# A change to a kernel

A Trainium2 kernel in Tile for eight cores. Each change is traced through the code before it is run; then its result is given, and at the end why.

## The inputs

From the reference program:

~~~python
kernel_name = 'mk_cond_seq_d1_seqx_r2_a9e13e'
_drawn_inputs = setup_float32
def setup_float32(seed: int=0):
    np.random.seed(seed)
    _w = jnp.asarray
    def _rec_inputs():
        import jax
        import jax.numpy as jnp
        _rk = jax.random.key(0)
        x = 7.22e-05 + 1 * jax.random.normal(jax.random.fold_in(_rk, 1), (2, 2048, 512), jnp.float32)
        _lenS = 2048 - jax.random.randint(jax.random.fold_in(_rk, 7), (2,), 0, max(1, 2048 // 4) + 1, jnp.int32)
        _lenS2 = 2048 - jax.random.randint(jax.random.fold_in(_rk, 8), (2,), 0, max(1, 2048 // 4) + 1, jnp.int32)
        cond_1024 = 0.0061147 + 1.02565 * jax.random.normal(jax.random.fold_in(_rk, 11), (2, 512), jnp.float32)
        return (x, cond_1024)
    x, cond_1024 = _rec_inputs()
    def _L0_cond_setup():
        import jax, jax.numpy as jnp
        import numpy as np
        DIM = 512
        FF_MULT = 2
        EPS = 1e-06
        def _ln(x):
            mu = jnp.mean(x, axis=-1, keepdims=True)
            var = jnp.mean(jnp.square(x - mu), axis=-1, keepdims=True)
            return (x - mu) * jax.lax.rsqrt(var + EPS)
        key = jax.random.key(0)
        ks = jax.random.split(key, 12)
        b, n, d = (4, 1024, DIM)
        h = FF_MULT * d
        s = lambda fan_in: 1.0 / np.sqrt(fan_in)
        return {'x': jax.random.normal(ks[0], (b, n, d), jnp.float32), 't': jax.random.normal(ks[1], (b, d), jnp.float32), 'ada_w': jax.random.normal(ks[2], (d, 6 * d), jnp.float32) * s(d), 'ada_b': jnp.zeros((6 * d,), jnp.float32), 'ssm_w1': jax.random.normal(ks[3], (d, d), jnp.float32) * s(d), 'ssm_b1': jnp.zeros((d,), jnp.float32), 'ssm_w2': jax.random.normal(ks[4], (d, d), jnp.float32) * s(d), 'ssm_b2': jnp.zeros((d,), jnp.float32), 'ff_w1': jax.random.normal(ks[5], (d, h), jnp.float32) * s(d), 'ff_b1': jnp.zeros((h,), jnp.float32), 'ff_w2': jax.random.normal(ks[6], (h, d), jnp.float32) * s(h), 'ff_b2': jnp.zeros((d,), jnp.float32)}
    _L0_cond_all = _L0_cond_setup()
    _L0_cond_in = {k: v for k, v in _L0_cond_all.items() if k in ('ada_w', 'ada_b', 'ssm_w1', 'ssm_b1', 'ssm_w2', 'ssm_b2', 'ff_w1', 'ff_b1', 'ff_w2', 'ff_b2')}
    del _L0_cond_all
    return {'x': x, 'cond_1024': cond_1024, 'L0_cond_ada_w': _L0_cond_in['ada_w'], 'L0_cond_ada_b': _L0_cond_in['ada_b'], 'L0_cond_ssm_w1': _L0_cond_in['ssm_w1'], 'L0_cond_ssm_b1': _L0_cond_in['ssm_b1'], 'L0_cond_ssm_w2': _L0_cond_in['ssm_w2'], 'L0_cond_ssm_b2': _L0_cond_in['ssm_b2'], 'L0_cond_ff_w1': _L0_cond_in['ff_w1'], 'L0_cond_ff_b1': _L0_cond_in['ff_b1'], 'L0_cond_ff_w2': _L0_cond_in['ff_w2'], 'L0_cond_ff_b2': _L0_cond_in['ff_b2']}
def setup_float32(seed=0):
    import zlib
    import numpy as np
    out = dict(_drawn_inputs(seed))
    spreads = {'L0_cond_ada_b': (0.0, 0.1),
     'L0_cond_ssm_b1': (0.0, 0.1),
     'L0_cond_ssm_b2': (0.0, 0.1),
     'L0_cond_ff_b1': (0.0, 0.1),
     'L0_cond_ff_b2': (0.0, 0.1)}
    factors = {}
    for name, (base, spread) in spreads.items():
        noise = np.random.default_rng([zlib.crc32(name.encode()), seed]).standard_normal(out[name].shape)
        drawn = base * np.exp(spread * noise) if base else spread * noise
        out[name] = jnp.asarray(drawn.astype(out[name].dtype))
    for name, factor in factors.items():
        out[name] = (out[name] * factor).astype(out[name].dtype)
    return out
def setup_inputs():
    return {k: jnp.asarray(v).astype(jnp.bfloat16) for k, v in setup_float32(0).items()}
~~~

## The kernel

This version passes the check below.

~~~python
import concourse.bass as bass
import concourse.tile as tile
from concourse import mybir
from concourse.libnrt import (
    PhysicalAddress,
    get_dma_mask_from_physical,
    logical_to_physical_core_id,
)
from concourse.masks import make_identity
BF = mybir.dt.bfloat16
F32 = mybir.dt.float32
ALU = mybir.AluOpType
ACTF = mybir.ActivationFunctionType
ENG = mybir.EngineType
MESH = ("core_a", "core_b", "hbm")
P = 128
D = 512
NCH = 4
EPS = 1e-6
NPIECE = 6
NB = 40
def input_shard_spec():
    return {
        "x": ("core_a", ("core_b", "hbm"), None),
        "L0_cond_ada_w": (None, MESH),
    }
def kernel(tc: tile.TileContext, ins: dict, outs: list) -> None:
    nc = tc.nc
    x = ins["x"]
    out = outs[0].rearrange("b s d -> (b s) d")
    xin = x.rearrange("b (c p) d -> p (b c) d", p=P)
    NA = ins["L0_cond_ada_w"].shape[1]
    with (
        tc.sbuf_pool(name="w", bufs=1) as wp,
        tc.sbuf_pool(name="work", bufs=4) as wk,
        tc.psum_pool(name="ptr", bufs=2) as ptr,
        tc.psum_pool(name="ph", bufs=4) as php,
        tc.psum_pool(name="po", bufs=2) as pop,
    ):
        tT = wp.tile([P, 2, 4], BF, name="tT")
        adaw = wp.tile([P, 4, NA], BF, name="adaw")
        rows = wp.tile([NB, P], BF, name="rows")
        xs = wp.tile([P, NCH, D], BF, name="xs")
        w1 = wp.tile([P, 4, D], BF, name="w1")
        w2 = wp.tile([P, 4, D], BF, name="w2")
        f1 = wp.tile([P, 4, 2 * D], BF, name="f1")
        f2 = wp.tile([P, 8, D], BF, name="f2")
        b2B = wp.tile([P, D], BF, name="b2B")
        embs = wp.tile([P, 8, 3], F32, name="embs")
        embc = wp.tile([P, 8, 3], F32, name="embc")
        recv = wp.tile([P, 8, NCH, D], BF, name="recv")
        ob = wp.tile([P, NCH, D], BF, name="ob")
        dum = wp.tile([P, 256], BF, name="dum")
        ident = wp.tile([P, P], BF, name="ident")
        plus1 = wp.tile([P, NB], F32, name="plus1")
        gtab = wp.tile([1, 1], F32, name="gtab")
        nhalf = wp.tile([P, 1], F32, name="nhalf")
        with (
            tc.collective(
                replica_groups=[list(range(8))],
                shared_outs=[embc[:], recv[:]],
                sems=2 + 2 * NPIECE,
            ) as cc,
            tc.manual_schedule(
                engines={ENG.PE, ENG.DVE, ENG.Activation, ENG.Pool, ENG.SP}
            ),
        ):
            nc.vector.memset(dum[:], 0.0)
            nc.sync.dma_start(
                out=tT[:], in_=ins["cond_1024"].rearrange("b (p k) -> p b k", k=4)
            )
            nc.scalar.dma_start(out=xs[:, 0, :], in_=xin[:, 0, :])
            nc.sync.dma_start(
                out=adaw[:],
                in_=ins["L0_cond_ada_w"].rearrange("(p k) n -> p k n", k=4),
            )
            nc.vector.memset(gtab[:], 0.0)
            nc.scalar.activation(gtab[:], gtab[:], ACTF.Gelu)
            def row_load(name, lo, hi):
                nc.sync.dma_start(
                    out=rows[lo:hi, :], in_=ins[name].rearrange("(r p) -> r p", p=P)
                )
            row_load("L0_cond_ada_b", 0, 24)
            nc.sync.dma_start(out=xs[:, 1, :], in_=xin[:, 1, :])
            nc.sync.dma_start(out=xs[:, 2:4, :], in_=xin[:, 2:4, :])
            row_load("L0_cond_ssm_b1", 24, 28)
            row_load("L0_cond_ff_b1", 28, 36)
            row_load("L0_cond_ssm_b2", 36, 40)
            w1v = ins["L0_cond_ssm_w1"].rearrange("(k p) n -> p k n", p=P)
            nc.sync.dma_start(out=w1[:, 0:2, :], in_=w1v[:, 0:2, :])
            make_identity(nc, ident[:])
            nc.vector.memset(nhalf[:], -0.5)
            nc.vector.memset(plus1[:], 0.0)
            nc.vector.memset(plus1[:, 4:8], 1.0)
            nc.vector.memset(plus1[:, 16:20], 1.0)
            ps = php.tile([P, D], F32, name="ps", tag="h")
            pdum = ps[:, 0:256]
            pe2 = ps[:, 256:262].rearrange("p (m b) -> p m b", b=2)
            def dummies(n):
                for _ in range(n):
                    nc.tensor.matmul(pdum, dum[:, 0:P], dum[:], start=True, stop=True)
            mus = {}
            rss = {}
            def rstd(key, var):
                rs = wp.tile([P, 1], F32, name=f"rs{key}")
                ve = wp.tile([P, 1], F32, name=f"ve{key}")
                nc.gpsimd.tensor_scalar(ve[:], var, EPS, None, ALU.add)
                nc.gpsimd.tensor_tensor(rs[:], ve[:], nhalf[:], ALU.pow)
                rss[key] = rs[:]
            th = wp.tile([P, 2, 4], F32, name="th")
            nc.scalar.activation(th[:], tT[:], ACTF.Tanh, scale=0.5)
            st2 = wp.tile([P, 4, 2], BF, name="st2")
            nc.vector.scalar_tensor_tensor(
                st2[:].rearrange("p k b -> p b k"), th[:], 1.0, tT[:], ALU.add, ALU.mult
            )
            sts = {"a0": wk.tile([P, 6], F32, name="st", tag="st")}
            nc.vector.bn_stats(sts["a0"][:], xs[:, 0, :])
            mv0 = wp.tile([P, 2], F32, name="mv0")
            nc.vector.bn_aggr(mv0[:], sts["a0"][:])
            rstd("a0", mv0[:, 1:2])
            dummies(17)
            for m in range(3):
                for k in range(4):
                    nc.tensor.matmul(
                        pe2[:, m, :],
                        adaw[:, k, m * P : (m + 1) * P],
                        st2[:, k, :],
                        start=(k == 0),
                        stop=(k == 3),
                    )
            em = nc.vector.tensor_scalar(
                embs[:].rearrange("p (b s) m -> p b s m", b=2),
                pe2.rearrange("p m b -> p b m")
                .unsqueeze(2)
                .to_broadcast([P, 2, 4, 3]),
                0.5,
                None,
                ALU.mult,
            )
            inc = cc.remote_dma_broadcast_einops(
                embc[:], embs[:], remote_sem=cc.sems[0], rearrange="R P S F -> S P R F"
            )
            cc.wait_inc(cc.sems[0], inc, acquire=[embc[:]])
            def late_load(dst, src):
                d = nc.sync.dma_start(out=dst, in_=src)
                tc.add_manual_dep(
                    d.ins,
                    em.ins.name,
                    mybir.DependencyInfo(
                        mybir.DependencyClass.Sync, mybir.DependencyReason.DATA
                    ),
                    reason="the exchange goes first on the DMA queues",
                )
            late_load(w1[:, 2:4, :], w1v[:, 2:4, :])
            late_load(w2[:], ins["L0_cond_ssm_w2"].rearrange("(k p) n -> p k n", p=P))
            late_load(f1[:], ins["L0_cond_ff_w1"].rearrange("(k p) n -> p k n", p=P))
            late_load(f2[:], ins["L0_cond_ff_w2"].rearrange("(k p) n -> p k n", p=P))
            late_load(b2B[:], ins["L0_cond_ff_b2"][:].partition_broadcast(P))
            def bn_dve(key, src):
                sts[key] = wk.tile([P, 6], F32, name="st", tag="st")
                nc.vector.bn_stats(sts[key][:], src)
            def aggr_dve(key, finish=True):
                mv = wp.tile([P, 2], F32, name=f"mv{key}")
                nc.vector.bn_aggr(mv[:], sts[key][:])
                mus[key] = mv[:, 0:1]
                if finish:
                    rstd(key, mv[:, 1:2])
                return mv[:, 1:2]
            junk = wp.tile([P, D], BF, name="junk")
            def stats_act(key, src):
                sm = wp.tile([P, 1], F32, name=f"sm{key}")
                mu = wp.tile([P, 1], F32, name=f"mu{key}")
                nb = wp.tile([P, 1], F32, name=f"nb{key}")
                va = wp.tile([P, 1], F32, name=f"va{key}")
                nc.scalar.activation(junk[:], src, ACTF.Identity, accum_out=sm[:])
                nc.scalar.activation(nb[:], sm[:], ACTF.Copy, scale=-(D**-1.5))
                nc.scalar.activation(mu[:], sm[:], ACTF.Copy, scale=1.0 / D)
                nc.scalar.activation(
                    junk[:], src, ACTF.Square, bias=nb[:], scale=D**-0.5, accum_out=va[:]
                )
                mus[key] = mu[:]
                return va[:]
            def ln_norm(key, dst, src):
                nc.vector.tensor_scalar(
                    dst, src, mus[key], rss[key], ALU.subtract, ALU.mult
                )
            xh = wp.tile([P, NCH, D], BF, name="xh")
            nT = wp.tile([P, 4, D], BF, name="nT")
            x2h = wp.tile([P, NCH, D], BF, name="x2h")
            n2T = wp.tile([P, 4, D], BF, name="n2T")
            bcol = wp.tile([P, NB], F32, name="bcol")
            cols = wp.tile([P, 6, 4], F32, name="cols")
            def transposes(src, c0, n, parts):
                trs = {}
                for (pool, tag), js in parts:
                    tr = pool.tile([P, len(js), n * P], BF, name="tr", tag=tag)
                    for i in range(n):
                        for a, j in enumerate(js):
                            nc.tensor.transpose(
                                tr[:, a, i * P : (i + 1) * P],
                                src[:, c0 + i, j * P : (j + 1) * P],
                                ident[:],
                            )
                            trs[j] = tr[:, a, :]
                return trs
            def modulate_dve(trs, dst, c0, n, v, js):
                for j in js:
                    nc.vector.tensor_scalar(
                        dst[:, j, c0 * P : (c0 + n) * P],
                        trs[j],
                        cols[:, v + 1, j : j + 1],
                        cols[:, v, j : j + 1],
                        ALU.mult,
                        ALU.add,
                    )
            def modulate_act(trs, dst, c0, n, v, js):
                for j in js:
                    nc.scalar.activation(
                        dst[:, j, c0 * P : (c0 + n) * P],
                        trs[j],
                        ACTF.Identity,
                        bias=cols[:, v, j : j + 1],
                        scale=cols[:, v + 1, j : j + 1],
                    )
            TR, OO, HH = (ptr, "tr"), (pop, "o"), (php, "h")
            mus["a0"] = mv0[:, 0:1]
            bn_dve("a1", xs[:, 1, :])
            ln_norm("a0", xh[:, 0, :], xs[:, 0, :])
            aggr_dve("a1")
            dummies(5)
            prow = php.tile([P, NB], BF, name="prow", tag="h")
            nc.tensor.transpose(prow[:], rows[:], ident[0:NB, 0:NB])
            nc.vector.tensor_tensor(bcol[:], prow[:], plus1[:], ALU.add)
            bn_dve("a2", xs[:, 2, :])
            var2 = aggr_dve("a2", False)
            var3 = stats_act("a3", xs[:, 3, :])
            dummies(1)
            tr0 = transposes(xh, 0, 1, ((TR, (0, 1, 2)), (OO, (3,))))
            dummies(9)
            nc.vector.tensor_tensor(
                cols[:],
                embc[:].rearrange("p r m -> p (r m)").rearrange("p (v j) -> p v j", j=4),
                bcol[:, 0:24].rearrange("p (v j) -> p v j", j=4),
                ALU.add,
            )
            ln_norm("a1", xh[:, 1, :], xs[:, 1, :])
            tr1 = transposes(xh, 1, 1, ((TR, (0, 1, 2)), (HH, (3,))))
            gcol = wp.tile([P, 2, 4], BF, name="gcol")
            gbcol = wp.tile([P, 1, 4], BF, name="gbcol")
            nc.gpsimd.tensor_copy(gcol[:], cols[:, 2:6:3, :])
            nc.gpsimd.tensor_tensor(
                gbcol[:, 0, :], cols[:, 2, :], bcol[:, 36:40], ALU.mult
            )
            rstd("a2", var2)
            rstd("a3", var3)
            modulate_act(tr0, nT, 0, 1, 0, (3,))
            modulate_dve(tr0, nT, 0, 1, 0, (0, 1, 2))
            modulate_dve(tr1, nT, 1, 1, 0, (0, 1, 2))
            def row_bcast(col, g, pool, tag):
                pg = pool.tile([P, D], F32, name="pg", tag=tag)
                for j in range(4):
                    nc.tensor.matmul(
                        pg[:, j * P : (j + 1) * P],
                        col[:, g, j : j + 1].to_broadcast([P, P]),
                        ident[:],
                        start=True,
                        stop=True,
                    )
                return pg
            gB = wp.tile([P, 2, D], BF, name="gB")
            gb = wp.tile([P, 2, D], BF, name="gb")
            hT = wp.tile([P, 4, D], BF, name="hT")
            def mm1(c0, n, jo):
                ph = php.tile([P, 256], F32, name="ph", tag="h")
                for k in range(4):
                    nc.tensor.matmul(
                        ph[:, 0 : n * P],
                        w1[:, k, jo * P : (jo + 1) * P],
                        nT[:, k, c0 * P : (c0 + n) * P],
                        start=(k == 0),
                        stop=(k == 3),
                    )
                nc.scalar.activation(
                    hT[:, jo, c0 * P : (c0 + n) * P],
                    ph[:, 0 : n * P],
                    ACTF.Gelu,
                    bias=bcol[:, 24 + jo : 25 + jo],
                )
            xr = wp.tile([P, NCH, D], BF, name="xr")
            def resid1(c):
                nc.gpsimd.tensor_tensor(xr[:, c, :], xs[:, c, :], gb[:, 0, :], ALU.add)
            w2g = wp.tile([P, 4, D], BF, name="w2g")
            def gate1(eng, k):
                eng.tensor_tensor(w2g[:, k, :], w2[:, k, :], gB[:, 0, :], ALU.mult)
            pgA = row_bcast(gcol, 0, *OO)
            nc.scalar.copy(gB[:, 0, :], pgA[:])
            modulate_act(tr1, nT, 1, 1, 0, (3,))
            pgB = row_bcast(gbcol, 0, *OO)
            for jo in range(2):
                mm1(0, 1, jo)
            nc.scalar.copy(gb[:, 0, :], pgB[:])
            for jo in range(2, 4):
                mm1(0, 1, jo)
            resid1(0)
            resid1(1)
            ln_norm("a2", xh[:, 2, :], xs[:, 2, :])
            for k in range(4):
                gate1(nc.vector, k)
            for jo in range(4):
                mm1(1, 1, jo)
            ln_norm("a3", xh[:, 3, :], xs[:, 3, :])
            x1 = wp.tile([P, NCH, D], BF, name="x1")
            x1r = wp.tile([P, NCH, D], BF, name="x1r")
            f2g = wp.tile([P, 8, D], BF, name="f2g")
            def mm2(c):
                po = pop.tile([P, D], F32, name="po", tag="o")
                for k in range(4):
                    nc.tensor.matmul(
                        po[:],
                        hT[:, k, c * P : (c + 1) * P],
                        w2g[:, k, :],
                        start=(k == 0),
                        stop=(k == 3),
                    )
                return po
            def add1(c, po):
                nc.vector.tensor_tensor(x1[:, c, :], po[:], xr[:, c, :], ALU.add)
            def norm2(c):
                ln_norm(f"b{c}", x2h[:, c, :], x1[:, c, :])
            def bn2(c):
                bn_dve(f"b{c}", x1[:, c, :])
            def aggr2(c):
                aggr_dve(f"b{c}")
            def trans2(c):
                trs = transposes(x2h, c, 1, ((TR, (0, 1, 2, 3)),))
                modulate_dve(trs, n2T, c, 1, 3, (0, 1, 2, 3))
            def gate2(eng, k):
                eng.tensor_tensor(f2g[:, k, :], f2[:, k, :], gB[:, 1, :], ALU.mult)
            gT = wp.tile([P, 8, D], BF, name="gT")
            def ff1(c):
                for jo in range(8):
                    ph = php.tile([P, 256], F32, name="ph", tag="h")
                    for k in range(4):
                        nc.tensor.matmul(
                            ph[:, 0:P],
                            f1[:, k, jo * P : (jo + 1) * P],
                            n2T[:, k, c * P : (c + 1) * P],
                            start=(k == 0),
                            stop=(k == 3),
                        )
                    nc.scalar.activation(
                        gT[:, jo, c * P : (c + 1) * P],
                        ph[:, 0:P],
                        ACTF.Gelu_apprx_tanh,
                        bias=bcol[:, 28 + jo : 29 + jo],
                    )
            def ff2(c, a, b, before=None, middle=None):
                po = pop.tile([P, D], F32, name="po", tag="o")
                for k in range(8):
                    nc.tensor.matmul(
                        po[:, 0 : b - a],
                        gT[:, k, c * P : (c + 1) * P],
                        f2g[:, k, a:b],
                        start=(k == 0),
                        stop=(k == 7),
                    )
                    if k == 1 and middle is not None:
                        trans2(middle)
                if before:
                    before(c)
                nc.vector.tensor_tensor(
                    ob[:, c, a:b], po[:, 0 : b - a], x1r[:, c, a:b], ALU.add
                )
            def resid2(c):
                nc.vector.tensor_tensor(x1r[:, c, :], x1[:, c, :], gb[:, 1, :], ALU.add)
            po0 = mm2(0)
            trh = transposes(xh, 2, 2, ((TR, (0, 1)), (TR, (2, 3))))
            po1 = mm2(1)
            add1(0, po0)
            modulate_dve(trh, nT, 2, 2, 0, (0, 1))
            modulate_act(trh, nT, 2, 2, 0, (2, 3))
            bn2(0)
            aggr2(0)
            resid1(2)
            add1(1, po1)
            bn2(1)
            pgC = row_bcast(gcol, 1, *HH)
            for jo in range(4):
                mm1(2, 2, jo)
            nc.scalar.copy(gB[:, 1, :], pgC[:])
            nc.scalar.activation(gtab[:], gtab[:], ACTF.Gelu_apprx_tanh)
            norm2(0)
            aggr2(1)
            resid1(3)
            trans2(0)
            po2 = mm2(2)
            norm2(1)
            po3 = mm2(3)
            add1(2, po2)
            ff1(0)
            for k in (7, 6, 5):
                gate2(nc.gpsimd, k)
            nc.gpsimd.tensor_tensor(gb[:, 1, :], gB[:, 1, :], b2B[:], ALU.mult)
            for k in range(5):
                gate2(nc.vector, k)
            add1(3, po3)
            trans2(1)
            bn2(2)
            aggr2(2)
            ff2(0, 0, D, resid2)
            ff1(1)
            norm2(2)
            bn2(3)
            aggr2(3)
            norm2(3)
            ff2(1, 0, D, resid2, 2)
            ff1(2)
            ff2(2, 0, 256, resid2, 3)
            ff2(2, 256, D)
            ff1(3)
            ff2(3, 0, 256, resid2)
            ff2(3, 256, D)
            orow = out.rearrange("(r c p) d -> c p r d", r=8, p=P)
            pieces = [(0, 0, D), (1, 0, D)]
            pieces += [(c, a, a + 256) for c in (2, 3) for a in (0, 256)]
            def mask_of(arm, rank, root):
                me = logical_to_physical_core_id(
                    arm.logical - arm.logical % 8 + rank, arm.node_id_4, trn_type="TRN2"
                )
                return get_dma_mask_from_physical(me, root)
            for arm in tc.SwitchCoreId([ENG.Pool, ENG.SP], n=256):
                rank = arm.logical % 8
                root = logical_to_physical_core_id(
                    arm.logical - rank, arm.node_id_4, trn_type="TRN2"
                )
                if rank == 0:
                    cc.wait_entry_barrier(synchronizes=[recv[:, 1:8, :, :]])
                    for i, (c, a, b) in enumerate(pieces):
                        nc.sync.dma_start(out=orow[c, :, 0, a:b], in_=ob[:, c, a:b])
                        for s, lo, hi in ((1 + 2 * i, 1, 4), (2 + 2 * i, 4, 8)):
                            n = sum(
                                bin(mask_of(arm, r, root)).count("1")
                                for r in range(lo, hi)
                            )
                            cc.wait_inc(cc.sems[s], n, acquire=[recv[:, lo:hi, c, a:b]])
                            nc.sync.dma_start(
                                out=orow[c, :, lo:hi, a:b], in_=recv[:, lo:hi, c, a:b]
                            )
                else:
                    pa = PhysicalAddress.from_phys(root)
                    mask = mask_of(arm, rank, root)
                    for i, (c, a, b) in enumerate(pieces):
                        cc.remote_dma(
                            recv[:, rank, c, a:b],
                            ob[:, c, a:b],
                            remote_sem=cc.sems[1 + 2 * i if rank < 4 else 2 + 2 * i],
                            local_sem=cc.sems[1 + 2 * NPIECE],
                            pid=pa.pnc,
                            routing_id=pa.rid,
                            dma_engine_mask=mask,
                        )
                    cc.wait_inc(
                        cc.sems[1 + 2 * NPIECE],
                        NPIECE * bin(mask).count("1"),
                        acquire_for_writing=[ob[:]],
                        block_collective=True,
                    )
~~~

## The check

Each version is built for the chip and then run in the instruction-level simulator with its race detector on. The run must end, and the outputs must be finite and agree with the reference within bounds. A version can fail by a data race, a semaphore race, a deadlock, NaN or inf, wrong values, a read of memory that it has not written, or a refusal by the build. The simulator fills memory that was never written with NaN and refuses most reads of bytes that still belong to an earlier tile. Tile gives a tile its slot at its first write; tiles of one tag take their slots in the order in which the code first writes them, while other ready work may be reordered; a deadlock over slots is found when the kernel is built.

## Change 1, to the kernel above

~~~diff
--- before.py
+++ after.py
@@ -18,7 +18,7 @@
 NCH = 4
 EPS = 1e-6
 NPIECE = 6
-NB = 40
+NB = 36
 def input_shard_spec():
     return {
         "x": ("core_a", ("core_b", "hbm"), None),
@@ -45,7 +45,8 @@
         w2 = wp.tile([P, 4, D], BF, name="w2")
         f1 = wp.tile([P, 4, 2 * D], BF, name="f1")
         f2 = wp.tile([P, 8, D], BF, name="f2")
-        b2B = wp.tile([P, D], BF, name="b2B")
+        b2B = wp.tile([P, 2, D], BF, name="b2B")
+        w1s = wp.tile([P, 4, D], BF, name="w1s")
         embs = wp.tile([P, 8, 3], F32, name="embs")
         embc = wp.tile([P, 8, 3], F32, name="embc")
         recv = wp.tile([P, 8, NCH, D], BF, name="recv")
@@ -69,11 +70,12 @@
             nc.sync.dma_start(
                 out=tT[:], in_=ins["cond_1024"].rearrange("b (p k) -> p b k", k=4)
             )
-            nc.scalar.dma_start(out=xs[:, 0, :], in_=xin[:, 0, :])
-            nc.sync.dma_start(
+            nc.scalar.dma_start(
                 out=adaw[:],
                 in_=ins["L0_cond_ada_w"].rearrange("(p k) n -> p k n", k=4),
             )
+            nc.sync.dma_start(out=xs[:, 0, :], in_=xin[:, 0, :])
+            nc.sync.dma_start(out=xs[:, 1, :], in_=xin[:, 1, :])
             nc.vector.memset(gtab[:], 0.0)
             nc.scalar.activation(gtab[:], gtab[:], ACTF.Gelu)
             def row_load(name, lo, hi):
@@ -81,11 +83,9 @@
                     out=rows[lo:hi, :], in_=ins[name].rearrange("(r p) -> r p", p=P)
                 )
             row_load("L0_cond_ada_b", 0, 24)
-            nc.sync.dma_start(out=xs[:, 1, :], in_=xin[:, 1, :])
-            nc.sync.dma_start(out=xs[:, 2:4, :], in_=xin[:, 2:4, :])
             row_load("L0_cond_ssm_b1", 24, 28)
             row_load("L0_cond_ff_b1", 28, 36)
-            row_load("L0_cond_ssm_b2", 36, 40)
+            nc.sync.dma_start(out=xs[:, 2, :], in_=xin[:, 2, :])
             w1v = ins["L0_cond_ssm_w1"].rearrange("(k p) n -> p k n", p=P)
             nc.sync.dma_start(out=w1[:, 0:2, :], in_=w1v[:, 0:2, :])
             make_identity(nc, ident[:])
@@ -103,9 +103,9 @@
             rss = {}
             def rstd(key, var):
                 rs = wp.tile([P, 1], F32, name=f"rs{key}")
-                ve = wp.tile([P, 1], F32, name=f"ve{key}")
-                nc.gpsimd.tensor_scalar(ve[:], var, EPS, None, ALU.add)
-                nc.gpsimd.tensor_tensor(rs[:], ve[:], nhalf[:], ALU.pow)
+                nc.gpsimd.scalar_tensor_tensor(
+                    rs[:], var, EPS, nhalf[:], ALU.add, ALU.pow
+                )
                 rss[key] = rs[:]
             th = wp.tile([P, 2, 4], F32, name="th")
             nc.scalar.activation(th[:], tT[:], ACTF.Tanh, scale=0.5)
@@ -113,22 +113,20 @@
             nc.vector.scalar_tensor_tensor(
                 st2[:].rearrange("p k b -> p b k"), th[:], 1.0, tT[:], ALU.add, ALU.mult
             )
-            sts = {"a0": wk.tile([P, 6], F32, name="st", tag="st")}
-            nc.vector.bn_stats(sts["a0"][:], xs[:, 0, :])
-            mv0 = wp.tile([P, 2], F32, name="mv0")
-            nc.vector.bn_aggr(mv0[:], sts["a0"][:])
-            rstd("a0", mv0[:, 1:2])
-            dummies(17)
+            sts = {}
+            dummies(15)
+            first = None
             for m in range(3):
                 for k in range(4):
-                    nc.tensor.matmul(
+                    mm = nc.tensor.matmul(
                         pe2[:, m, :],
                         adaw[:, k, m * P : (m + 1) * P],
                         st2[:, k, :],
                         start=(k == 0),
                         stop=(k == 3),
                     )
-            em = nc.vector.tensor_scalar(
+                    first = first or mm
+            nc.vector.tensor_scalar(
                 embs[:].rearrange("p (b s) m -> p b s m", b=2),
                 pe2.rearrange("p m b -> p b m")
                 .unsqueeze(2)
@@ -145,17 +143,21 @@
                 d = nc.sync.dma_start(out=dst, in_=src)
                 tc.add_manual_dep(
                     d.ins,
-                    em.ins.name,
+                    first.ins.name,
                     mybir.DependencyInfo(
                         mybir.DependencyClass.Sync, mybir.DependencyReason.DATA
                     ),
                     reason="the exchange goes first on the DMA queues",
                 )
             late_load(w1[:, 2:4, :], w1v[:, 2:4, :])
-            late_load(w2[:], ins["L0_cond_ssm_w2"].rearrange("(k p) n -> p k n", p=P))
+            late_load(xs[:, 3, :], xin[:, 3, :])
+            w2v = ins["L0_cond_ssm_w2"].rearrange("(k p) n -> p k n", p=P)
+            late_load(b2B[:, 0, :], ins["L0_cond_ssm_b2"][:].partition_broadcast(P))
+            late_load(w2[:, 0:2, :], w2v[:, 0:2, :])
+            late_load(w2[:, 2:4, :], w2v[:, 2:4, :])
             late_load(f1[:], ins["L0_cond_ff_w1"].rearrange("(k p) n -> p k n", p=P))
             late_load(f2[:], ins["L0_cond_ff_w2"].rearrange("(k p) n -> p k n", p=P))
-            late_load(b2B[:], ins["L0_cond_ff_b2"][:].partition_broadcast(P))
+            late_load(b2B[:, 1, :], ins["L0_cond_ff_b2"][:].partition_broadcast(P))
             def bn_dve(key, src):
                 sts[key] = wk.tile([P, 6], F32, name="st", tag="st")
                 nc.vector.bn_stats(sts[key][:], src)
@@ -190,78 +192,98 @@
             n2T = wp.tile([P, 4, D], BF, name="n2T")
             bcol = wp.tile([P, NB], F32, name="bcol")
             cols = wp.tile([P, 6, 4], F32, name="cols")
-            def transposes(src, c0, n, parts):
-                trs = {}
-                for (pool, tag), js in parts:
-                    tr = pool.tile([P, len(js), n * P], BF, name="tr", tag=tag)
-                    for i in range(n):
-                        for a, j in enumerate(js):
-                            nc.tensor.transpose(
-                                tr[:, a, i * P : (i + 1) * P],
-                                src[:, c0 + i, j * P : (j + 1) * P],
-                                ident[:],
-                            )
-                            trs[j] = tr[:, a, :]
-                return trs
-            def modulate_dve(trs, dst, c0, n, v, js):
+            def transposes(src, c):
+                tr = ptr.tile([P, 4, P], BF, name="tr", tag="tr")
+                for j in range(4):
+                    nc.tensor.transpose(
+                        tr[:, j, :], src[:, c, j * P : (j + 1) * P], ident[:]
+                    )
+                return tr
+            def modulate_dve(tr, dst, c, v, js):
                 for j in js:
                     nc.vector.tensor_scalar(
-                        dst[:, j, c0 * P : (c0 + n) * P],
-                        trs[j],
+                        dst[:, j, c * P : (c + 1) * P],
+                        tr[:, j, :],
                         cols[:, v + 1, j : j + 1],
                         cols[:, v, j : j + 1],
                         ALU.mult,
                         ALU.add,
                     )
-            def modulate_act(trs, dst, c0, n, v, js):
+            def modulate_act(tr, dst, c, v, js):
                 for j in js:
                     nc.scalar.activation(
-                        dst[:, j, c0 * P : (c0 + n) * P],
-                        trs[j],
+                        dst[:, j, c * P : (c + 1) * P],
+                        tr[:, j, :],
                         ACTF.Identity,
                         bias=cols[:, v, j : j + 1],
                         scale=cols[:, v + 1, j : j + 1],
                     )
-            TR, OO, HH = (ptr, "tr"), (pop, "o"), (php, "h")
-            mus["a0"] = mv0[:, 0:1]
-            bn_dve("a1", xs[:, 1, :])
+            def evac1(c, tr):
+                nc.scalar.copy(nT[:, :, c * P : (c + 1) * P], tr[:])
+            def w1_dve(k, h):
+                nc.vector.tensor_scalar(
+                    w1s[:, k, h * 256 : (h + 1) * 256],
+                    w1[:, k, h * 256 : (h + 1) * 256],
+                    cols[:, 1, k : k + 1],
+                    None,
+                    ALU.mult,
+                )
+            def w1_act(k, h):
+                nc.scalar.activation(
+                    w1s[:, k, h * 256 : (h + 1) * 256],
+                    w1[:, k, h * 256 : (h + 1) * 256],
+                    ACTF.Copy,
+                    scale=cols[:, 1, k : k + 1],
+                )
+            bn_dve("a0", xs[:, 0, :])
+            aggr_dve("a0")
+            var1 = stats_act("a1", xs[:, 1, :])
+            bn_dve("a2", xs[:, 2, :])
             ln_norm("a0", xh[:, 0, :], xs[:, 0, :])
-            aggr_dve("a1")
+            var2 = aggr_dve("a2", False)
+            rstd("a1", var1)
             dummies(5)
             prow = php.tile([P, NB], BF, name="prow", tag="h")
             nc.tensor.transpose(prow[:], rows[:], ident[0:NB, 0:NB])
             nc.vector.tensor_tensor(bcol[:], prow[:], plus1[:], ALU.add)
-            bn_dve("a2", xs[:, 2, :])
-            var2 = aggr_dve("a2", False)
-            var3 = stats_act("a3", xs[:, 3, :])
-            dummies(1)
-            tr0 = transposes(xh, 0, 1, ((TR, (0, 1, 2)), (OO, (3,))))
-            dummies(9)
+            dummies(8)
+            tr0 = transposes(xh, 0)
+            evac1(0, tr0)
+            dummies(2)
             nc.vector.tensor_tensor(
                 cols[:],
                 embc[:].rearrange("p r m -> p (r m)").rearrange("p (v j) -> p v j", j=4),
                 bcol[:, 0:24].rearrange("p (v j) -> p v j", j=4),
                 ALU.add,
             )
+            colsb = wp.tile([P, 6, 4], BF, name="colsb")
+            nc.gpsimd.tensor_copy(colsb[:], cols[:])
+            rstd("a2", var2)
+            for k in range(3):
+                w1_dve(k, 0)
+            w1_act(3, 0)
+            w1_act(3, 1)
             ln_norm("a1", xh[:, 1, :], xs[:, 1, :])
-            tr1 = transposes(xh, 1, 1, ((TR, (0, 1, 2)), (HH, (3,))))
-            gcol = wp.tile([P, 2, 4], BF, name="gcol")
-            gbcol = wp.tile([P, 1, 4], BF, name="gbcol")
-            nc.gpsimd.tensor_copy(gcol[:], cols[:, 2:6:3, :])
-            nc.gpsimd.tensor_tensor(
-                gbcol[:, 0, :], cols[:, 2, :], bcol[:, 36:40], ALU.mult
-            )
-            rstd("a2", var2)
-            rstd("a3", var3)
-            modulate_act(tr0, nT, 0, 1, 0, (3,))
-            modulate_dve(tr0, nT, 0, 1, 0, (0, 1, 2))
-            modulate_dve(tr1, nT, 1, 1, 0, (0, 1, 2))
-            def row_bcast(col, g, pool, tag):
+            pb = php.tile([P, 4], F32, name="pb", tag="h")
+            for jo in range(4):
+                for k in range(4):
+                    nc.tensor.matmul(
+                        pb[:, jo : jo + 1],
+                        w1[:, k, jo * P : (jo + 1) * P],
+                        colsb[:, 0, k : k + 1],
+                        start=(k == 0),
+                        stop=(k == 3),
+                    )
+            b1c = wp.tile([P, 4], F32, name="b1c")
+            nc.vector.tensor_tensor(b1c[:], pb[:], bcol[:, 24:28], ALU.add)
+            for k in range(3):
+                w1_dve(k, 1)
+            def row_bcast(v, pool, tag):
                 pg = pool.tile([P, D], F32, name="pg", tag=tag)
                 for j in range(4):
                     nc.tensor.matmul(
                         pg[:, j * P : (j + 1) * P],
-                        col[:, g, j : j + 1].to_broadcast([P, P]),
+                        colsb[:, v, j : j + 1].to_broadcast([P, P]),
                         ident[:],
                         start=True,
                         stop=True,
@@ -275,16 +297,18 @@
                 for k in range(4):
                     nc.tensor.matmul(
                         ph[:, 0 : n * P],
-                        w1[:, k, jo * P : (jo + 1) * P],
+                        w1s[:, k, jo * P : (jo + 1) * P],
                         nT[:, k, c0 * P : (c0 + n) * P],
                         start=(k == 0),
                         stop=(k == 3),
                     )
+                return ph
+            def gelu1(c0, n, jo, ph):
                 nc.scalar.activation(
                     hT[:, jo, c0 * P : (c0 + n) * P],
                     ph[:, 0 : n * P],
                     ACTF.Gelu,
-                    bias=bcol[:, 24 + jo : 25 + jo],
+                    bias=b1c[:, jo : jo + 1],
                 )
             xr = wp.tile([P, NCH, D], BF, name="xr")
             def resid1(c):
@@ -292,22 +316,30 @@
             w2g = wp.tile([P, 4, D], BF, name="w2g")
             def gate1(eng, k):
                 eng.tensor_tensor(w2g[:, k, :], w2[:, k, :], gB[:, 0, :], ALU.mult)
-            pgA = row_bcast(gcol, 0, *OO)
+            def gate_bias(i):
+                nc.gpsimd.tensor_tensor(gb[:, i, :], gB[:, i, :], b2B[:, i, :], ALU.mult)
+            ph0 = mm1(0, 1, 0)
+            pgA = row_bcast(2, pop, "o")
+            ph1 = mm1(0, 1, 1)
+            tr1 = transposes(xh, 1)
+            evac1(1, tr1)
+            gelu1(0, 1, 0, ph0)
             nc.scalar.copy(gB[:, 0, :], pgA[:])
-            modulate_act(tr1, nT, 1, 1, 0, (3,))
-            pgB = row_bcast(gbcol, 0, *OO)
-            for jo in range(2):
-                mm1(0, 1, jo)
-            nc.scalar.copy(gb[:, 0, :], pgB[:])
+            gelu1(0, 1, 1, ph1)
             for jo in range(2, 4):
-                mm1(0, 1, jo)
+                gelu1(0, 1, jo, mm1(0, 1, jo))
+            gate_bias(0)
+            ln_norm("a2", xh[:, 2, :], xs[:, 2, :])
+            bn_dve("a3", xs[:, 3, :])
+            aggr_dve("a3")
+            for k in range(4):
+                gate1(nc.vector, k)
             resid1(0)
             resid1(1)
-            ln_norm("a2", xh[:, 2, :], xs[:, 2, :])
-            for k in range(4):
-                gate1(nc.vector, k)
             for jo in range(4):
-                mm1(1, 1, jo)
+                gelu1(1, 1, jo, mm1(1, 1, jo))
+            tr2 = transposes(xh, 2)
+            evac1(2, tr2)
             ln_norm("a3", xh[:, 3, :], xs[:, 3, :])
             x1 = wp.tile([P, NCH, D], BF, name="x1")
             x1r = wp.tile([P, NCH, D], BF, name="x1r")
@@ -332,8 +364,12 @@
             def aggr2(c):
                 aggr_dve(f"b{c}")
             def trans2(c):
-                trs = transposes(x2h, c, 1, ((TR, (0, 1, 2, 3)),))
-                modulate_dve(trs, n2T, c, 1, 3, (0, 1, 2, 3))
+                tr = transposes(x2h, c)
+                if c == 0:
+                    modulate_dve(tr, n2T, c, 3, (0, 1, 2, 3))
+                else:
+                    modulate_act(tr, n2T, c, 3, (2, 3))
+                    modulate_dve(tr, n2T, c, 3, (0, 1))
             def gate2(eng, k):
                 eng.tensor_tensor(f2g[:, k, :], f2[:, k, :], gB[:, 1, :], ALU.mult)
             gT = wp.tile([P, 8, D], BF, name="gT")
@@ -374,19 +410,18 @@
             def resid2(c):
                 nc.vector.tensor_tensor(x1r[:, c, :], x1[:, c, :], gb[:, 1, :], ALU.add)
             po0 = mm2(0)
-            trh = transposes(xh, 2, 2, ((TR, (0, 1)), (TR, (2, 3))))
+            tr3 = transposes(xh, 3)
+            evac1(3, tr3)
             po1 = mm2(1)
             add1(0, po0)
-            modulate_dve(trh, nT, 2, 2, 0, (0, 1))
-            modulate_act(trh, nT, 2, 2, 0, (2, 3))
             bn2(0)
             aggr2(0)
             resid1(2)
             add1(1, po1)
             bn2(1)
-            pgC = row_bcast(gcol, 1, *HH)
+            pgC = row_bcast(5, php, "h")
             for jo in range(4):
-                mm1(2, 2, jo)
+                gelu1(2, 2, jo, mm1(2, 2, jo))
             nc.scalar.copy(gB[:, 1, :], pgC[:])
             nc.scalar.activation(gtab[:], gtab[:], ACTF.Gelu_apprx_tanh)
             norm2(0)
@@ -400,18 +435,18 @@
             ff1(0)
             for k in (7, 6, 5):
                 gate2(nc.gpsimd, k)
-            nc.gpsimd.tensor_tensor(gb[:, 1, :], gB[:, 1, :], b2B[:], ALU.mult)
+            gate_bias(1)
             for k in range(5):
                 gate2(nc.vector, k)
             add1(3, po3)
             trans2(1)
             bn2(2)
             aggr2(2)
+            bn2(3)
+            aggr2(3)
             ff2(0, 0, D, resid2)
             ff1(1)
             norm2(2)
-            bn2(3)
-            aggr2(3)
             norm2(3)
             ff2(1, 0, D, resid2, 2)
             ff1(2)
@@ -435,8 +470,14 @@
                 )
                 if rank == 0:
                     cc.wait_entry_barrier(synchronizes=[recv[:, 1:8, :, :]])
+                    def own(c, a, b):
+                        nc.sync.dma_start(out=orow[c, :, 0, a:b], in_=ob[:, c, a:b])
                     for i, (c, a, b) in enumerate(pieces):
-                        nc.sync.dma_start(out=orow[c, :, 0, a:b], in_=ob[:, c, a:b])
+                        if i < 4:
+                            own(c, a, b)
+                        elif i == 4:
+                            own(3, 0, 256)
+                            own(3, 256, D)
                         for s, lo, hi in ((1 + 2 * i, 1, 4), (2 + 2 * i, 4, 8)):
                             n = sum(
                                 bin(mask_of(arm, r, root)).count("1")
~~~

### Trace

1. Hunks in order.
 - `NB` 40→36: `rows`, `plus1`, `prow`, `bcol`.
 - `b2B` gains a leading 2; `w1s` is added.
 - `adaw` moves to the scalar queue; the `xs` loads are reordered and split.
 - The `ssm_b2` row load is removed.
 - `rstd` becomes one gpsimd `scalar_tensor_tensor`.
 - The early a0 statistics move; the `late_load` anchor becomes `first`; late loads of `xs[:, 3, :]`, `b2B` halves and `w2` halves are added.
 - `transposes` uses one `tr` tile; `evac1`, `w1_dve`, `w1_act`, `pb`, `b1c`, `colsb` are new.
 - `mm1` is split from `gelu1`; `gate_bias` replaces `gbcol`.
 - `trans2` splits modulation; `bn2(3)`/`aggr2(3)` move up; rank 0 uses `own`.

2. Does 36 still cover every bias column? Rows 0:24, 24:28 and 28:36 are loaded, filling all 36 before the transpose with `ident[0:NB, 0:NB]`. Readers are `bcol[:, 0:24]`, `bcol[:, 24:28]` and `28 + jo` up to column 35. `plus1` ones at 4:8 and 16:20 fit. Nothing reads 36:40. The output is 36 bf16 columns, an even count, so the paired transpose writes the Trainium skill describes for PSUM land properly.

3. Is `xs` fully loaded? Chunks 0, 1 and 2 load early and 3 by `late_load`. Chunk 3 is first read by `bn_dve("a3", ...)`, traced after that load. `w1` is 0:2 early, 2:4 late; `w2` is 0:2 and 2:4; `b2B` halves 0 and 1 are both written before `gate_bias(0)` and `gate_bias(1)`. Each writer precedes its reader under the same tile.

4. Can the new anchor form a cycle? `first = first or mm` keeps the matmul m=0, k=0. It needs `adaw` (scalar queue), `st2` (from `tT`, the first SP load) and the dummies. None is behind a late load on SP. Late loads waiting on PE therefore proceed. They may overlap the exchange, which affects time only.

5. New `rstd`: `(var + EPS) pow nhalf`, with all operands `[P, 1]` fp32 in SBUF, written before use by `memset(nhalf)` and `bn_aggr` or ACT accumulation. No PSUM operand reaches gpsimd. The old pair used the same two ALU operations on this engine. The Trainium skill does not list this fused instruction for gpsimd, a small residual. Values agree.

6. Statistics by key: a0 by `aggr_dve` with `rstd`; a1 by `stats_act`, then `rstd("a1", var1)` before `ln_norm("a1")`; a2 by `aggr_dve("a2", False)`, then `rstd("a2", var2)` before its norm; a3 with `rstd`, before its norm. Every `mus` and `rss` entry exists at trace time. The `st` tag has 4 slots, and each tile is consumed by its own `bn_aggr` shortly after; at most two are live.

7. Is the folded modulation right? The old form was W1ᵀ(scale·xh + shift) + b1. Now `w1s[p,k,:] = w1 * cols[:, 1, k]`, where row k·128+p matches the channel of `nT[:, k, :]`. `evac1` copies plain transposes. `pb[:, jo]` sums `w1[:, k, jo]ᵀ colsb[:, 0, k]` over four k, and `b1c` adds `bcol[:, 24:28]`. Coverage of `w1s`: k=0..2 h=0, k=3 both halves, k=0..2 h=1: all eight blocks. jo=0,1 read columns 0:256 and jo=2,3 the rest, traced after their writers. bf16 rounding is of the same size as before.

8. Do the four `pb` groups in one bank spoil one another? Each group closes at k=3 before the next `start=True`. That clears bits, not data, by the Trainium skill's PSUM page, and finished columns receive no further accumulation. It closes.

9. Gates: `row_bcast(2)` and `row_bcast(5)` match the old `cols[:, 2:6:3, :]`. `gate_bias(0)` is gate·b2 elementwise, traced after the copy to `gB[:, 0, :]` and before `resid1(0)`. `gate_bias(1)` follows the copy to `gB[:, 1, :]` and precedes `ff2(0, 0, D, resid2)`, where `gb[:, 1, :]` is first read.

10. PSUM slots: 2+4+2 is all 8 banks. Tag `h`: ps, prow, pb, ph0 fill four. ph1 needs a release: ps ends with `dummies(2)`, earlier on PE, and the `embs` read. jo=2 can follow prow, read into `bcol`; jo=3 can follow pb, read into `b1c`. Then each ph is freed by its gelu. Does pgC with four ph tiles block, since its copy follows the fourth gelu? pgC holds one slot, jo=0..2 take three, and jo=3 takes jo=0's, freed by an earlier gelu; slots come from a free pool. No cycle.

11. Tag `tr`: tr0 is freed by `evac1(0)`, tr1 by `evac1(1)`, so tr2 and tr3 follow, and `trans2` tiles after. Each is 4·128·2 = 1024 bytes, within one bank. Tag `o`: pgA is freed at the gB copy, po0 by `add1(0)`, po1 by `add1(1)`; po2 and po3 follow those.

12. Cross-engine order in the middle. PE: tr0, pb, ph0, pgA, ph1, tr1, jo 2 and 3. ACT: evac1(0), two w1_act, evac1(1), gelu 0, copy gB, gelu 1, 2, 3. DVE: cols, three w1_dve, ln_norm a1, b1c, three w1_dve, ln_norm a2. ph0 needs w1s h=0 from DVE and ACT, both earlier there. tr1 needs ln_norm a1, which needs Pool's a1. Gelu 0 needs b1c, which needs pb, already issued by PE. Pool's `gate_bias(0)` waits on ACT, then rstd a3 runs; DVE's gate1 needs gB and w2. Acyclic.

13. Later: `mm2(0)` needs w2g; tr3 needs ln_norm a3, earlier on DVE; `evac1(3)` precedes the gelus of `mm1(2, 2, jo)`. `trans2(c)` for c>0 has ACT and DVE reading one bank, which Tile's bank tracking serializes. In `ff2(1, ..., 2)` the ACT modulates follow ff1(1)'s gelus, already needed by that PE work. `bn2(3)` follows `add1(3)`. Acyclic.

14. Rank 0 outputs: i=0..3 store own pieces, i=4 stores both halves of chunk 3, i=5 none. All six are covered once; waits and counts on `cc.sems` are unchanged, and peers need nothing from the moved store.

15. `w1_act` uses Copy with a per-partition fp32 scale; the ScalarE page allows pointer scales. SBUF growth is about 5 KiB, far from the limit given a 32 KiB `recv` as the largest tile.

16. Weighing: no certain fault emerged. The riskiest new access is the read of `w1s` by `mm1`, closed by the eight-block coverage in step 7. The fused gpsimd instruction is the remaining doubt about legality. The forecast is a pass.

Verdict before the run: it passes the check (chance of passing: 83 in 100).

### Result

The version was refused by the build.

~~~text
ValueError: I-208: Engine Pool is invalid for TensorScalarPtr instruction. Must be DVE. A scalar_tensor_tensor runs only on the Vector engine (DVE), and the compiler refuses the program. Use nc.vector.scalar_tensor_tensor
~~~

## Trying a fix

Steps 5 and 16 named this doubt: whether the fused instruction is legal on gpsimd. I-208 answers it: the `nc.gpsimd.scalar_tensor_tensor` in `rstd`, the only one on Pool, is refused because TensorScalarPtr must be on DVE. The Pool pair `tensor_scalar` and `tensor_tensor` passed before, so only that line needs undoing.

~~~diff
--- before.py
+++ after.py
@@ -104,7 +104,7 @@
             def rstd(key, var):
                 rs = wp.tile([P, 1], F32, name=f"rs{key}")
-                nc.gpsimd.scalar_tensor_tensor(
-                    rs[:], var, EPS, nhalf[:], ALU.add, ALU.pow
-                )
+                ve = wp.tile([P, 1], F32, name=f"ve{key}")
+                nc.gpsimd.tensor_scalar(ve[:], var, EPS, None, ALU.add)
+                nc.gpsimd.tensor_tensor(rs[:], ve[:], nhalf[:], ALU.pow)
                 rss[key] = rs[:]
             th = wp.tile([P, 2, 4], F32, name="th")
~~~

Both restored instructions stood on Pool in the passing version, with the same operands and the same arithmetic. Each key is passed to `rstd` once, so the `ve` names stay distinct, and they cost a few bytes per partition. The remaining risk is a fault that the build refusal hid: the slot order of tag `h`, the late loads tied to `first`, or the weight folding in bf16. The traced order shows no cycle there, so a pass is likely. Chance of passing: 82 in 100.

The patched version passed the check.

The run confirms that the patched version builds and passes the simulator check; it was not run on a chip. The patch cures the fault. It gives up one part of the change, the single fused Pool instruction in `rstd`, and takes back the `ve` tile and a second Pool instruction. All the other hunks remain and passed together; none was tested alone. No other place needs mending.

## Why change 1 failed

The rule comes from the build message: a `scalar_tensor_tensor` is accepted only on the Vector engine. The `nc.gpsimd` prefix fixes the engine, so nothing can move the operation there. Before the change, `rstd` kept to `tensor_scalar` and `tensor_tensor`, two forms that the build accepts on Pool, for the same formula. Operand shapes, dtypes and memory were not at issue.

On a chip. The build refuses this version, so no program exists and nothing reaches a chip.

The trace in hindsight. Step 5 went wrong. It checked placement, shapes and write order, then argued "The old pair used the same two ALU operations on this engine". That assumed legality follows from the ALU operations, whereas here it belongs to the instruction form together with the engine. It then called the open question "a small residual". The printed code hinted at the limit: the passing kernel issues its only `scalar_tensor_tensor` on `nc.vector`, and on Pool spends two instructions and an extra tile on the same formula.

Step 16 named the `w1s` reads as the riskiest access and kept the Pool instruction only as a remaining doubt; the instruction should have ranked first. The patched version keeps the `w1s` reads unchanged and passes.

To carry over. When a change fuses two Pool instructions into one, check that the fused instruction itself is allowed on Pool: `scalar_tensor_tensor` is accepted only on the Vector engine, even where its ALU operations ran on Pool as `tensor_scalar` and `tensor_tensor`.
